# A change to a kernel

A Trainium2 kernel in raw Bass. Each change is traced through the code before it is run; then its result is given, and at the end why.

## The inputs

The reference program's inputs, by name, type and shape:

~~~text
x: float32 [3125, 64]
src: int32 [53125]
dst: int32 [53125]
edge_attr_16: float32 [53125, 16]
L0_gnn_W1: float32 [64, 64]
L0_gnn_b1: float32 [64]
L0_gnn_W2: float32 [64, 64]
L0_gnn_b2: float32 [64]
L0_gnn_gamma: float32 [64]
L0_gnn_beta: float32 [64]
L1_gnn_W1: float32 [64, 256]
L1_gnn_b1: float32 [256]
L1_gnn_W2: float32 [256, 256]
L1_gnn_b2: float32 [256]
L1_gnn_W3: float32 [256, 64]
L1_gnn_b3: float32 [64]
L2_gnn_enc_W: float32 [64, 64]
L2_gnn_enc_b: float32 [64]
L2_gnn_msg_W1: float32 [3, 144, 64]
L2_gnn_msg_b1: float32 [3, 64]
L2_gnn_msg_W2: float32 [3, 64, 64]
L2_gnn_msg_b2: float32 [3, 64]
L2_gnn_gru_Wih: float32 [3, 64, 192]
L2_gnn_gru_Whh: float32 [3, 64, 192]
L2_gnn_gru_bih: float32 [3, 192]
L2_gnn_gru_bhh: float32 [3, 192]
L2_gnn_ro_W1: float32 [64, 64]
L2_gnn_ro_b1: float32 [64]
L2_gnn_ro_W2: float32 [64, 64]
L2_gnn_ro_b2: float32 [64]
L3_gnn_W1: float32 [64, 64]
L3_gnn_a_src1: float32 [64]
L3_gnn_a_dst1: float32 [64]
L3_gnn_b1: float32 [64]
L3_gnn_W2: float32 [64, 64]
L3_gnn_a_src2: float32 [64]
L3_gnn_a_dst2: float32 [64]
L3_gnn_b2: float32 [64]
~~~

## The kernel

This version passes the check below. Parts that the changes do not touch are left out, as marked.

~~~python
from contextlib import ExitStack
import concourse.bass as bass
from concourse import mybir
F32 = mybir.dt.float32
I32 = mybir.dt.int32
I16 = mybir.dt.int16
BF16 = mybir.dt.bfloat16
F8 = mybir.dt.float8e4
F8_WIDE = mybir.dt.float8e5
ALU = mybir.AluOpType
ACT = mybir.ActivationFunctionType
AX = mybir.AxisListType
P = 128
N, E, D = 3125, 53125, 64
NT = -(-N // P)
NP = NT * P
COLS, GROUPS = 8, 4
# ... lines 18 to 22 left out
TRIPS = L // SPAN
RING, QRING, ERING = 8, 4, 4
W = D + 1
WG = D + 2
# ... lines 27 to 34 left out
NLAYER = 3
# ... lines 36 to 39 left out
PHASES = {
    "gin0": [("l0_carry", "V"), ("l0_T", "A"), ("l0_w1", "A"), ("l0_w2", "A"), ("l0_stats", "V")],
    "gin0_end": [("l0_bn", "A"), ("l0_back", "V")] + [("l0_" + n, w) for n, w in NORM],
    "gin1": [("l1_carry", "V"), ("l1_T", "A"), ("l1_w1a", "A"), ("l1_w1b", "A"), ("l1_w2a", "A"), ("l1_w2b", "A"),
# ... lines 44 to 46 left out
for _l in range(NLAYER):
    PHASES[f"gru{_l}"] = [(f"T{_l}", "A"), (f"agg{_l}", "A"), (f"rz{_l}", "A"),
                          (f"cell{_l}", "V"), (f"tanh{_l}", "A"), (f"state{_l}", "V")]
    PHASES[f"gru{_l}"] += ([(f"pq{_l + 1}", "V")] if _l < NLAYER - 1 else
                           [("ro1", "A"), ("l2_back", "V")] + [("l2_" + n, w) for n, w in NORM]
                           + [("gT0", "A"), ("gh0", "A")])
PHASES["gat0"] = [("gtop0", "V"), ("gexp0", "A"), ("gmix0", "V"), ("gT1", "A"), ("gh1", "A")]
PHASES["gat1"] = [("gtop1", "V"), ("gexp1", "A"), ("gmix1", "V")]
# ... lines 55 to 57 left out
def wave(phase):
    names = [name for name, _ in PHASES[phase]]
    return [(names[k], step - k) for step in range(NC + len(names) - 1) for k in reversed(range(len(names)))
            if 0 <= step - k < NC]
ORDER = [item for phase in PHASES for item in wave(phase)]
WHO = {name: who for stages in PHASES.values() for name, who in stages}
# ... lines 64 to 70 left out
class Pass:
# ... lines 72 to 91 left out
    def columns(self):
        return [j * COLS + COLS - h + x for h, js, _ in self.places() for j in js for x in range(h)]
# ... lines 94 to 100 left out
PASSES = ([Pass(0, HOT, lent=(2, 2, 1, 1)), Pass(1, HOT, fed=KEPT)]
          + [Pass(2 + l, HOT, fed=KEPT, lent=(2, 2, 1, 1)) for l in range(NLAYER)]
# ... lines 103 to 106 left out
BANKS_BEFORE = [sum(w.banks for w in PASSES[:k]) * TRIPS for k in range(len(PASSES) + 1)]
# ... lines 108 to 133 left out
        self.eng, self.sem, self.n = eng, sem, 0
    def link(self, ins):
        ins.then_inc(self.sem, 1)
        self.n += 1
        self.eng.wait_ge(self.sem, self.n)
# ... lines 139 to 142 left out
def build(nc, a, out):
    with ExitStack() as ctx:
# ... lines 145 to 147 left out
        def sem(name):
            return ctx.enter_context(nc.semaphore(name))
# ... lines 150 to 152 left out
        qtab = [dram(f"qtab{l}", (NP, D)) for l in range(NLAYER)]
# ... lines 154 to 164 left out
        FM = [big[:, PLACE[k] * NP:(PLACE[k] + 1) * NP] for k in range(8)]
# ... lines 166 to 174 left out
        yN = nodes[:, 0:NT * W].rearrange("p (t d) -> p t d", t=NT)
# ... lines 176 to 188 left out
        q_row = sb("q_row", [P, NLAYER, D])
# ... lines 190 to 196 left out
        first = sb("first", [P, NT])
# ... lines 198 to 240 left out
        centre = sb("centre", [D, D])
        off_mean = sb("off_mean", [P, 4])
        enc_w, enc_b = sb("enc_w", [D, P]), sb("enc_b", [P, 1])
        w_pq = sb("w_pq", [P, NLAYER, 2 * D])
        w_e = nodes[:, 0:NLAYER * D]
        w_e_parts = sb("w_e_parts", [P, 3, NLAYER * D], BF16)
        w_e_mix = sb("w_e_mix", [P, NLAYER * D], BF16)
        node_minus = sb("node_minus", [P, NT])
        b_pq = sb("b_pq", [P, NLAYER, 2 * D])
        w_m2 = sb("w_m2", [W, NLAYER, D])
        w_rz = sb("w_rz", [P, NLAYER, P])
        w_n = sb("w_n", [P, NLAYER, P])
        b_z, b_r = sb("b_z", [P, NLAYER, 2]), sb("b_r", [P, NLAYER, 2])
        b_n = sb("b_n", [P, NLAYER, 2])
# ... lines 255 to 274 left out
            home = edge_side[:] if way.k == 0 else beyond
            return home[:, 0:way.u * 3 * way.width].rearrange("p (u k d) -> p u k d", k=3, d=way.width)
        def rest_of(way):
            home = edge_side[:]
            return home[:, 0:NT * way.width].rearrange("p (t d) -> p t d", d=way.width)
        ef_raw = [edge_side[:, n * EIGHTH:(n + 1) * EIGHTH] for n in range(2)]
        ef_parts = ringE.rearrange("p s n -> p (s n)")[:, 0:3 * EIGHTH].rearrange("p (k n) -> p k n", k=3)
        zeros = gN.rearrange("p t d -> p (t d)")[:, 0:2 * L]
        dst_i = gN.rearrange("p t d -> p (t d)")[:, 2 * L:3 * L - 14].bitcast(I32)
        dst_tail = ad_e[:].rearrange("p l o -> p (l o)")[:, 0:14].bitcast(I32)
        ps = ctx.enter_context(nc.psum_tensor("ps", [P, 8, 512], F32))
        src_in, edges_in, x_in, weights_in = sem("src_in"), sem("edges_in"), sem("x_in"), sem("weights_in")
        hot_src_in, hot_src_made, hot_src_out = sem("hot_src_in"), sem("hot_src_made"), sem("hot_src_out")
        consts_made = sem("consts_made")
        zero_made, zeros_out = sem("zero_made"), sem("zeros_out")
        rows_ready, rows_in, rows_used = sem("rows_ready"), sem("rows_in"), sem("rows_used")
        first_ready, first_out, first_in = sem("first_ready"), sem("first_out"), sem("first_in")
        prep_done = sem("prep_done")
        pens_ready, pens_turned = sem("pens_ready"), sem("pens_turned")
        lasts_ready, lasts_turned = sem("lasts_ready"), sem("lasts_turned")
        filled, done_a, done_v = sem("filled"), sem("done_a"), sem("done_v")
        vchain = sem("vchain")
        split_ready = sem("split_ready")
        src_hot_in = [sem(f"src_hot_in{s}") for s in range(2)]
        hot_ready, hot_used = sem("hot_ready"), sem("hot_used")
        hot_kept, hot_fed = ([sem(f"{name}{q}") for q in range(len(TILES))] for name in ("hot_kept", "hot_fed"))
        gap_made, lent_ready = sem("gap_made"), sem("lent_ready")
        ef_raw_in, ef_split, ef_mix_out = [sem(f"ef_raw_in{n}") for n in range(2)], sem("ef_split"), sem("ef_mix_out")
        w_e_split, w_e_in = sem("w_e_split"), sem("w_e_in")
        bank_done, evicted, parts_used = sem("bank_done"), sem("evicted"), sem("parts_used")
        gathered = [sem(f"gathered{s}") for s in range(RING)]
        slot_open = [sem(f"slot_open{s}") for s in range(RING)]
        q_in = [sem(f"q_in{s}") for s in range(QRING)]
        ef_in = [sem(f"ef_in{s}") for s in range(ERING)]
        hot_ef_in = sem("hot_ef_in")
        edge_product, edge_added = sem("edge_product"), sem("edge_added")
        edge_summed, clipped = sem("edge_summed"), sem("clipped")
        summed = sem("summed")
        gap_ready, weighted = sem("gap_ready"), sem("weighted")
        sums_in = [sem(f"sums_in{c}") for c in range(NC)]
        table_out, qtable_out = sem("table_out"), sem("qtable_out")
        q_scattered, q_row_in = sem("q_scattered"), sem("q_row_in")
        adtab_out, ad_scattered = sem("adtab_out"), sem("ad_scattered")
        ad_row_in, ad_in = sem("ad_row_in"), sem("ad_in")
        maxima_ready, maxima_turned = sem("maxima_ready"), sem("maxima_turned")
        carries_ready, carries_turned = sem("carries_ready"), sem("carries_turned")
        tail_gap, tail_scale, tails_ready = sem("tail_gap"), sem("tail_scale"), sem("tails_ready")
        bn_scale_ready, bn_done = sem("bn_scale_ready"), sem("bn_done")
        spread_ready, spread_done = sem("spread_ready"), sem("spread_done")
        prep_filled, prep_drained = sem("prep_filled"), sem("prep_drained")
        deg_ready, carried, node_weighted, normed = sem("deg_ready"), sem("carried"), sem("node_weighted"), sem("normed")
        out_done = sem("out_done")
        OPEN = 8
        def done(name, c):
            return (done_a if WHO[name] == "A" else done_v), DONE_AT[name, c]
        src_d, dst_d, x_d, ef_d = a["src"], a["dst"], a["x"], a["edge_attr_16"]
        FILL = lambda name, c: (filled, FILLED_AT[name, c])
        STATE = FM[1][D:P]
        pq = FM[6].rearrange("p (t d) -> p t d", t=NT)
        turned = FM[2][:, 0:3 * D]
        enc_wide = FM[2][:, 3 * D:3 * D + P]
        before_part = FM[7][:, 0:NT * W].rearrange("p (t d) -> p t d", d=W)
        def narrow(t):
            return {"saturate": False} if t in KEPT_TILES else {}
        def rows_made(k, t):
            return slice(0, BESIDE.start if 2 <= k < 5 and t == NT - 1 else P)
        def chunk_of(table, c):
            return table.rearrange("(t p) d -> p t d", p=P)[:, tiles(c).start:tiles(c).stop]
        def chunk(x, c, width=D):
            return x[:, tiles(c).start:tiles(c).stop, 0:width]
        def rows_of(k, g):
            return ringG[:, slot_of(k, g), 0:COLS * PASSES[k].width]
        def last_row_of(k):
            w = PASSES[k].width
            return rows_of(k, NG - 1)[:, (COLS - 1) * w:]
        def last_row_wide(k):
            return ringG[:, slot_of(k, NG - 1), (COLS - 1) * D:COLS * D + 1]
        ef_raw_d = ef_d.rearrange("f (h x) -> (f h) x", h=8)
        def ef_mix_d(k):
            return ef_mix[k * EF:(k + 1) * EF].rearrange("f (h x) -> (f h) x", h=8)
        sums_g = sums[0:EP].rearrange("(p l) d -> p (l d)", p=P)
        sums_wg = sums_w[0:EP].rearrange("(p l) d -> p (l d)", p=P)
        q_g = q_at_start.rearrange("(p l) d -> p (l d)", p=P)
        ad_g = ad_at_start.rearrange("(p l) d -> p (l d)", p=P)
        wih, whh = (a[f"L2_gnn_gru_W{n}"].rearrange("l k n -> k l n") for n in ("ih", "hh"))
        bih, bhh = (a[f"L2_gnn_gru_b{n}"].rearrange("l (g d) -> d l g", g=3) for n in ("ih", "hh"))
        weight_loads = [
            (w01[:], a["L0_gnn_W1"]), (w02[:], a["L0_gnn_W2"]),
            (c0[:, 0:1], a["L0_gnn_b1"].unsqueeze(1)), (c0[:, 1:2], a["L0_gnn_b2"].unsqueeze(1)),
            (c0[:, 2:3], a["L0_gnn_gamma"].unsqueeze(1)), (c0[:, 3:4], a["L0_gnn_beta"].unsqueeze(1)),
            (w11[:], a["L1_gnn_W1"]), (w12[:], a["L1_gnn_W2"].rearrange("(k p) n -> p k n", p=P)),
            (w13[:], a["L1_gnn_W3"].rearrange("(k p) n -> p k n", p=P)),
            (c1[:, 0:1], a["L1_gnn_b1"][0:P].unsqueeze(1)), (c1[:, 1:2], a["L1_gnn_b1"][P:HID].unsqueeze(1)),
            (c1[:, 2:3], a["L1_gnn_b2"][0:P].unsqueeze(1)), (c1[:, 3:4], a["L1_gnn_b2"][P:HID].unsqueeze(1)),
            (enc_w[:, D:P], a["L2_gnn_enc_W"]), (enc_b[D:P], a["L2_gnn_enc_b"].unsqueeze(1)),
            (w_pq[D:P, :, 0:D], a["L2_gnn_msg_W1"][:, 0:D, :].rearrange("l k n -> k l n")),
            (w_pq[D:P, :, D:2 * D], a["L2_gnn_msg_W1"][:, D:2 * D, :].rearrange("l k n -> k l n")),
            (w_m2[0:D], a["L2_gnn_msg_W2"].rearrange("l k n -> k l n")),
# ... lines 373 to 382 left out
            (b_pq[:, :, D:2 * D], a["L2_gnn_msg_b1"].partition_broadcast(P)),
        ]
        for n in range(len(COMBOS)):
            weight_loads.append((w_e[n * EF:(n + 1) * EF].rearrange("k (l n) -> k l n", l=NLAYER),
# ... lines 387 to 400 left out
        def _(sp):
# ... lines 402 to 426 left out
            def load_hot_edges(l, i):
                k, way = 2 + l, PASSES[2 + l]
                if i:
                    sp.wait_ge(bank_done, BANKS_BEFORE[k] + i * way.banks)
# ... lines 431 to 469 left out
            def feed_piece(k, i, q):
                way, m = PASSES[k], k * TRIPS + i
                if i == 0:
                    sp.wait_ge(bank_done, BANKS_BEFORE[k])
                elif q < len(TILES) - 1:
                    sp.wait_ge(hot_used, (len(TILES) - 1) * (m - 1) + q + 1)
                else:
                    sp.wait_ge(bank_done, BANKS_BEFORE[k] + i * way.banks)
# ... lines 478 to 488 left out
            def store_features(n):
                sp.wait_ge(ef_split, n + 1)
                for k, (x, _) in enumerate(COMBOS):
# ... lines 492 to 504 left out
            sp.dma_start(first_d[0:NP].rearrange("(t p) o -> p (t o)", p=P), first[:]).then_inc(first_out, 16)
# ... lines 506 to 515 left out
            sp.wait_ge(w_e_split, 1)
            for k, (_, y) in enumerate(COMBOS):
                sp.dma_start(w_e_mix[k * EF:(k + 1) * EF], w_e_parts[k * EF:(k + 1) * EF, y]).then_inc(w_e_in, 16)
# ... lines 519 to 534 left out
            for l in range(NLAYER):
# ... lines 536 to 567 left out
            for c in range(NC):
                sp.wait_ge(normed, c + 1)
                t = range(tiles(c).start, min(tiles(c).stop, full))
                if len(t):
                    sp.dma_start(out[t.start * P:t.stop * P].rearrange("(t p) d -> p t d", p=P),
                                 yN[:, t.start:t.stop, 0:D]).then_inc(out_done, 16)
            sp.dma_start(out[full * P:N], yN[0:N - full * P, full, 0:D]).then_inc(out_done, 16)
            sp.wait_ge(out_done, 16 * (-(-full * P // CH) + 1))
        @block.gpsimd
        def _(pool):
# ... lines 578 to 623 left out
            for l in range(NLAYER):
# ... lines 625 to 644 left out
        def _(act):
            def evict(k, i, banks=None):
# ... lines 647 to 654 left out
                for b in banks:
                    n = min(2, way.u - 2 * b)
                    act.wait_ge(bank_done, BANKS_BEFORE[k] + i * way.banks + b + 1)
                    nc.scalar.copy(parts_of(way)[:, 2 * b:2 * b + n].rearrange("p u k d -> p u (k d)"),
                                   ps[:, b, :].rearrange("p (u x) -> p u x", u=2)[:, 0:n, 0:3 * way.width]
                                   ).then_inc(evicted, 1)
            gaps_made = [0]
            def make_lent(k, i, q):
# ... lines 663 to 665 left out
                if i == 0:
                    if q == 0 and k == 0:
                        act.wait_ge(split_ready, 1)
                    elif q == 0:
                        act.wait_ge(bank_done, BANKS_BEFORE[k])
# ... lines 671 to 673 left out
                else:
                    act.wait_ge(bank_done, BANKS_BEFORE[k] + i * way.banks)
# ... lines 676 to 732 left out
            def run_wave(phase, work):
                for name, c in wave(phase):
                    if WHO[name] == "A":
                        if is_filled(name):
                            act.wait_ge(*FILL(name, c))
                        work[name](c, cols(c)).then_inc(done_a, 1)
            def bank(c, lo=0, hi=D):
                n = cols(c)
                return ps[lo:hi, c, 0:n.stop - n.start]
            def turn_to(array, rows=D):
                return lambda c, n: drain(array[0:rows, n], bank(c, 0, rows), ACT.Copy)
# ... lines 744 to 753 left out
            def attention_table(c, n):
                nc.scalar.copy(chunk(gN, c, W), turned_banks(c, 0, W))
                nc.scalar.copy(chunk(adN, c, 2), turned_banks(c, W, WX))
                return nc.scalar.copy(chunk(yN, c), turned_banks(c, 1, W))
            act.sem_inc(evicted, OPEN)
# ... lines 759 to 773 left out
            act.wait_ge(prep_filled, 1)
            nc.scalar.copy(turned[:, 0:D], ps[:, 7, 0:D]).then_inc(prep_drained, 1)
            nc.scalar.copy(turned[0:D, D:3 * D], ps[0:D, 7, D:3 * D]).then_inc(prep_drained, 1)
            nc.scalar.activation(enc_wide[D:P], ident[D:P, :], ACT.Identity, bias=enc_b[D:P], scale=0.0
                                 ).then_inc(prep_drained, 1)
            act.wait_ge(prep_filled, 2)
            nc.scalar.copy(ew_pq[:], ps[0:D, 7, 3 * D:3 * D + P]).then_inc(prep_drained, 1)
# ... lines 781 to 783 left out
            run_wave("gin0", {
                "l0_T": turn_to(FM[0]),
                "l0_w1": lambda c, n: drain(FM[1][0:D, n], bank(c), ACT.Relu, c0[:, 0:1]),
                "l0_w2": lambda c, n: drain(FM[2][0:D, n], bank(c), ACT.Identity, c0[:, 1:2])})
# ... lines 788 to 790 left out
            run_wave("gin0_end", {
                "l0_bn": lambda c, n: nc.scalar.activation(FM[1][0:D, n], FM[2][0:D, n], ACT.Relu, bias=bn[:, 7:8],
                                                           scale=bn[:, 5:6]),
                "l0_std": std("l0_back")})
            act_pass(1)
            run_wave("gin1", {
                "l1_T": turn_to(FM[0]),
                "l1_w1a": lambda c, n: drain(FM[1][:, n], bank(c, 0, P), ACT.Relu, c1[:, 0:1]),
                "l1_w1b": lambda c, n: drain(FM[2][:, n], bank(c, 0, P), ACT.Relu, c1[:, 1:2]),
                "l1_w2a": lambda c, n: drain(FM[3][:, n], bank(c, 0, P), ACT.Relu, c1[:, 2:3]),
                "l1_w2b": lambda c, n: drain(FM[4][:, n], bank(c, 0, P), ACT.Relu, c1[:, 3:4]),
                "l1_std": std("l1_back"), "l2_T": turn_to(FM[0])})
            run_wave("enc", {"enc": lambda c, n: drain(STATE[:, n], bank(c, D, P), ACT.Identity, enc_b[D:P])})
            for l in range(NLAYER):
                act_pass(2 + l)
                def gates(c, n, l=l):
                    drain(FM[4][D:P, n], bank(c), ACT.Sigmoid, b_z[0:D, l, 0:1])
                    return drain(FM[3][D:P, n], bank(c, D, P), ACT.Sigmoid, b_r[D:P, l, 0:1])
# ... lines 809 to 811 left out
                run_wave(f"gru{l}", {
                    f"T{l}": turn_to(FM[0], W), f"agg{l}": lambda c, n: drain(FM[1][0:D, n], bank(c), ACT.Copy),
                    f"rz{l}": gates, f"tanh{l}": new_value,
                    "ro1": lambda c, n: drain(FM[2][0:W, n], bank(c, 0, W), ACT.Relu, c_ro[:, 0:1]),
                    "l2_std": std("l2_back"), "gT0": turn_to(FM[0]), "gh0": attention_table})
            for l in range(2):
# ... lines 818 to 829 left out
                run_wave(f"gat{l}", {
                    f"gexp{l}": node_weights,
                    "gT1": lambda c, n: drain(FM[0][0:D, n], bank(c), ACT.Relu, g_b0[:]), "gh1": attention_table})
# ... lines 833 to 835 left out
        def _(v):
# ... lines 837 to 844 left out
            def run_wave(phase, work):
                for name, c in wave(phase):
                    if WHO[name] == "V":
                        work[name](c).then_inc(done_v, 1)
                        v.wait_ge(*done(name, c))
            def split_table(k, table):
# ... lines 851 to 856 left out
                if 2 <= k < 5:
                    link(v.tensor_copy(split[BESIDE, NT - 1, :].rearrange("r (x d) -> r x d", x=3),
                                       w_e_parts[BESIDE, :, (k - 2) * D:(k - 1) * D]))
                v.tensor_copy(opener[:, 0:3 * w], split[:, FIRST_TILE]).then_inc(split_ready, 1)
                v.wait_ge(split_ready, k + 1)
            def start_piece(k, i, q):
# ... lines 863 to 867 left out
                if i == 0:
                    if q == 0 and k:
                        v.wait_ge(bank_done, BANKS_BEFORE[k])
# ... lines 871 to 874 left out
                else:
                    v.wait_ge(bank_done, BANKS_BEFORE[k] + i * way.banks)
# ... lines 877 to 890 left out
            def take_products(k, i):
                way, m, first_g = PASSES[k], k * TRIPS + i, i * GROUPS
                part, w, s0 = parts_of(way), way.width, slot_of(k, first_g)
                v.wait_ge(evicted, OPEN + BANKS_BEFORE[k] + (i + 1) * way.banks)
# ... lines 895 to 904 left out
            def running(k, g, u, source, before):
                now = source[:, u * D:(u + 1) * D]
                c = g * COLS + u
                return v.scalar_tensor_tensor(now, before if u == 0 else source[:, (u - 1) * D:u * D],
# ... lines 909 to 982 left out
            def attend_trip(l, i):
# ... lines 984 to 986 left out
                for j in range(GROUPS):
# ... lines 988 to 1004 left out
                    before = zero_row[:, 1:WG] if g == 0 else rows_of(k, g - 1)[:, (COLS - 1) * WG + 1:]
                    for u in range(COLS):
# ... lines 1007 to 1011 left out
                        ins = v.scalar_tensor_tensor(rows[:, u, 1:WG], before, expo[:, g % 2, 0, u:u + 1],
                                                     rows[:, u, 1:WG], ALU.mult, ALU.add)
                        before = rows[:, u, 1:WG]
# ... lines 1015 to 1025 left out
            def spread(c):
                t, y, sq = tiles(c), chunk(yN, c), chunk(gN, c)
                link(v.tensor_tensor(sq, y, y, ALU.mult))
                return v.tensor_reduce(stat[:, t.start:t.stop], sq, AX.X, ALU.add)
            def norm(prefix, dst):
                def go(c):
# ... lines 1032 to 1035 left out
                    return v.tensor_tensor(chunk(dst, c), chunk(yN, c), wide(r), ALU.mult)
                return go
            def back(name):
                def go(c):
                    v.wait_ge(*FILL(name, c))
                    link(v.tensor_tensor(chunk(yN, c), chunk(xN, c), banked(c), ALU.add))
                    return spread(c)
                return go
            def node_sums(name, k, extra):
                def go(c):
                    v.wait_ge(sums_in[c], 16 * len(tiles(c)) * (k + 1))
                    v.wait_ge(*FILL(name, c))
                    link(v.tensor_tensor(chunk(yN, c), chunk(gN, c), banked(c), ALU.add))
                    return extra(c)
                return go
            def add_x(c):
                return v.tensor_tensor(chunk(yN, c), chunk(yN, c), chunk(xN, c), ALU.add)
            def message_table(l):
                def go(c):
                    v.wait_ge(*FILL(f"pq{l}", c))
                    return v.tensor_tensor(chunk(pq, c, P), banked(c, P), b_pq[:, l, :].unsqueeze(1).to_broadcast(
# ... lines 1057 to 1061 left out
            link(v.memset(b_pq[:, :, 0:D], 0.0))
# ... lines 1063 to 1110 left out
                                     ALU.add, accum_out=count[:, t:t + 1]))
                v.tensor_copy(edge_row[:, t:t + 1], ps[:, 6 + t % 2, L:L + 1]).then_inc(rows_used, 1)
            for n in range(COUNT_TRIPS):
                pooled_trip(0, COUNT_FROM + n, lambda j: count_row(n * GROUPS + j))
            for t in range(COUNT_TRIPS * GROUPS, NT):
                count_row(t)
            v.wait_ge(rows_used, NT)
            v.scalar_tensor_tensor(first[:], edge_row[:], float(L), count[:], ALU.mult, ALU.add
                                   ).then_inc(first_ready, 1)
            v.wait_ge(pens_turned, 1)
            link(v.tensor_copy(pen_row[:, 0:P], ps[0:1, 7, 0:P]))
            v.tensor_scalar(last_row[:], pen_row[:, 1:P + 1], -1.0, None, ALU.is_lt).then_inc(lasts_ready, 1)
            v.wait_ge(lasts_turned, 1)
            link(v.tensor_copy(last_of[:], ps[:, 7, 0:1]))
            v.wait_ge(weights_in, 16 * len(weight_loads))
            link(v.tensor_scalar(centre[:], ident[0:D, 0:D], -1.0 / D, None, ALU.add))
            link(v.tensor_copy(gwx[:, :, 1:W], gw[:]))
            mean_out(w13[:])
            mean_out(b13[:])
            mean_out(ro2[:].unsqueeze(1))
            mean_out(gwx[:, 1:2, 1:W])
            mean_out(g_b1[:].unsqueeze(1))
            link(v.tensor_tensor(b_z[0:D, :, 0], b_z[0:D, :, 0], b_z[0:D, :, 1], ALU.add))
            link(v.tensor_tensor(b_r[D:P, :, 0], b_r[D:P, :, 0], b_r[D:P, :, 1], ALU.add))
            link(v.tensor_copy(w_e_parts[:, 0], w_e))
            link(v.tensor_tensor(w_e, w_e, w_e_parts[:, 0], ALU.subtract))
            link(v.tensor_copy(w_e_parts[:, 1], w_e))
            v.tensor_tensor(w_e_parts[:, 2], w_e, w_e_parts[:, 1], ALU.subtract).then_inc(w_e_split, 1)
            pooled_trip(0, 10)
            v.wait_ge(first_in, 48)
            link(v.tensor_tensor(has[:], nxt[:], first[:], ALU.is_gt))
            link(v.tensor_tensor(deg[:], nxt[:], first[:], ALU.subtract))
            link(v.tensor_scalar(no_edge[:], has[:], BIG, -BIG, ALU.mult, ALU.add))
            link(v.tensor_scalar(tmp[:], nxt[:], -1.0 - EP, None, ALU.add))
            link(v.tensor_tensor(tmp[:], tmp[:], has[:], ALU.mult))
            link(v.tensor_scalar(tmp[:], tmp[:], float(EP), None, ALU.add))
            link(v.tensor_copy(end_i[:], tmp[:]))
            link(v.tensor_scalar(tmp[:], has[:], float(-SKIP), float(SKIP), ALU.mult, ALU.add))
            link(v.tensor_tensor(tmp[:], tmp[:], first[:], ALU.add))
            link(v.tensor_copy(start_i[:], tmp[:]))
            pooled_trip(0, 11)
            link(v.tensor_scalar(FM[1], FM[1], tail[:, 0:1], None, ALU.is_le))
            v.scalar_tensor_tensor(spans[:], FM[6], tail[:, 1:2], FM[1], ALU.is_gt, ALU.mult).then_inc(prep_done, 1)
            pooled_trip(0, 12)
            def chunk_stats(c):
                mean_out(chunk(xN, c))
                v.wait_ge(*done("l0_w2", c))
                return v.bn_stats(bn_chunk[:, c, :], FM[2][0:D, c * CH:min(N, (c + 1) * CH)])
            v.wait_ge(prep_drained, 4)
            link(v.tensor_tensor(b_pq[:, 0, :], b_pq[:, 0, :], ps[:, 7, 3 * D + P:3 * D + 2 * P], ALU.add))
            run_wave("gin0", {"l0_carry": node_sums("l0_carry", 0, add_x), "l0_stats": chunk_stats})
            link(v.bn_aggr(bn[:, 0:2], bn_chunk[:].rearrange("p c s -> p (c s)")))
            v.sem_inc(bn_scale_ready, 1)
            v.wait_ge(bn_done, 1)
            link(v.reciprocal(bn[:, 4:5], bn[:, 3:4]))
            link(v.tensor_tensor(bn[:, 5:6], bn[:, 4:5], c0[:, 2:3], ALU.mult))
            link(v.tensor_tensor(bn[:, 6:7], bn[:, 0:1], bn[:, 5:6], ALU.mult))
            v.tensor_tensor(bn[:, 7:8], c0[:, 3:4], bn[:, 6:7], ALU.subtract).then_inc(bn_scale_ready, 1)
            run_wave("gin0_end", {"l0_back": back("l0_back"), "l0_norm": norm("l0", xN)})
            split_table(1, xN[:])
            make_unit(1, 0)
            make_unit(1, 1)
            for i in range(TRIPS):
                pooled_trip(1, i)
                if i < 8:
                    raw = ef_raw[i % 2]
                    v.wait_ge(ef_raw_in[i % 2], 16 * (i // 2 + 1))
                    if i:
                        v.wait_ge(ef_mix_out, 16 * len(COMBOS) * i)
                    link(v.tensor_copy(ef_parts[:, 0], raw))
                    link(v.tensor_tensor(raw, raw, ef_parts[:, 0], ALU.subtract))
                    link(v.tensor_copy(ef_parts[:, 1], raw))
                    v.tensor_tensor(ef_parts[:, 2], raw, ef_parts[:, 1], ALU.subtract).then_inc(ef_split, 1)
            v.wait_ge(table_out, 16 * NC)
            run_wave("gin1", {"l1_carry": node_sums("l1_carry", 1, add_x), "l1_back": back("l1_back"),
                              "l1_norm": norm("l1", xN), "pq0": message_table(0)})
            for l in range(NLAYER):
                split_table(2 + l, pq[:, :, 0:D])
                make_unit(2 + l, 0)
                v.wait_ge(q_row_in, 16 * (l + 1))
                v.wait_ge(q_in[0], 16 * (l * (NG // QRING) + 1))
                for u in range(COLS):
                    link(running(2 + l, 0, u, ringQ[:, 0, :], q_row[:, l, :]))
                make_unit(2 + l, 1)
                for i in range(TRIPS):
                    message_trip(l, i)
                if l == NLAYER - 1:
                    link(v.memset(gN[:, :, W:WG], 1.0))
                v.tensor_copy(gN[:, :, D], deg[:]).then_inc(deg_ready, 1)
                def cell(c, l=l):
                    v.wait_ge(*FILL(f"cell{l}", c))
                    v.wait_ge(*done(f"rz{l}", c))
                    n = cols(c)
                    w, x = n.stop - n.start, FM[5][D:P, n]
                    link(v.scalar_tensor_tensor(x, ps[D:P, c, 0:w], b_n[D:P, l, 1:2], FM[3][D:P, n], ALU.add,
                                                ALU.mult))
                    return v.tensor_tensor(x, x, ps[0:D, c, 0:w], ALU.add)
                def state(c, l=l):
                    v.wait_ge(*done(f"tanh{l}", c))
# ... lines 1210 to 1214 left out
                run_wave(f"gru{l}", {f"cell{l}": cell, f"state{l}": state, f"pq{l + 1}": message_table(l + 1),
                                     "l2_back": back("l2_back"), "l2_norm": norm("l2", xN)})
            for l in range(2):
# ... lines 1218 to 1234 left out
                link(v.tensor_copy(val_row[:], ps[0:1, 7, 0:P]))
                link(v.tensor_tensor_scan(car_row[:, 0], pen_row[:, 0:P], val_row[:], -BIG, ALU.add, ALU.max))
                v.tensor_tensor_scan(car_row[:, 1, ::-1], pen_row[:, 1:P + 1][:, ::-1], car_row[:, 0, ::-1], -BIG,
                                     ALU.add, ALU.max).then_inc(carries_ready, 1)
                v.wait_ge(carries_turned, l + 1)
                link(v.tensor_copy(tail_max[:, 0:1], ps[:, 7, 0:1]))
                v.tensor_tensor(tail_max[:, 1:2], running_max[:, L:L + 1], tail_max[:, 0:1], ALU.subtract
                                ).then_inc(tail_gap, 1)
                v.wait_ge(tail_scale, l + 1)
                link(v.tensor_scalar(tails[:, 0:W], last_row_of(k)[:, 1:WG], tail_max[:, 1:2], None, ALU.mult))
                link(v.tensor_tensor(tails[:, W:W + 1], tail_max[:, 0:1], last_of[:], ALU.mult))
                v.tensor_copy(tails[:, W + 1:W + 2], last_of[:]).then_inc(tails_ready, 1)
                v.wait_ge(carried, l + 1)
                spanned = ps[:].rearrange("p c n -> p (c n)").rearrange("p (t d) -> p t d", d=P)[:, 0:NT]
                link(v.tensor_scalar(beside_it, spanned[:, :, W + 1], BIG, -BIG, ALU.mult, ALU.add))
                link(v.tensor_tensor(beside_it, beside_it, spanned[:, :, W], ALU.add))
                link(v.tensor_tensor(top_beside[:], beside_it, itself, ALU.max))
                def node_maxima(c, k=k, own=own):
                    v.wait_ge(sums_in[c], 16 * len(tiles(c)) * (k + 1))
                    t = slice(tiles(c).start, tiles(c).stop)
                    link(v.tensor_tensor(own[:, t], no_edge[:, t], gN[:, t, 0], ALU.add))
                    link(v.tensor_tensor(top[:, t], own[:, t], top_beside[:, t], ALU.max))
                    return v.tensor_tensor(gap3[:, t], three[:, t], wide(top[:, t], 3), ALU.subtract)
                def attend(c, l=l):
                    v.wait_ge(*done(f"gexp{l}", c))
                    t = slice(tiles(c).start, tiles(c).stop)
                    y, rows = chunk(yN, c), gN[:, t, 1:WG]
                    link(v.tensor_tensor(rows, rows, wide(gap3[:, t, 0], W), ALU.mult))
                    link(v.tensor_tensor(rows, rows, before_part[:, t], ALU.add))
                    link(v.tensor_tensor(y, y, wide(gap3[:, t, 2]), ALU.mult))
                    link(v.tensor_tensor(y, y, gN[:, t, 1:W], ALU.add))
                    link(v.scalar_tensor_tensor(tmp[:, t], gN[:, t, W], 1e-16, gap3[:, t, 2], ALU.add, ALU.add))
                    link(v.reciprocal(tmp[:, t], tmp[:, t]))
                    if l == 0:
                        link(v.memset(gN[:, t, W:WG], 1.0))
                        return v.tensor_tensor(y, y, wide(tmp[:, t]), ALU.mult)
                    link(v.tensor_tensor(y, y, wide(tmp[:, t]), ALU.mult))
                    link(add_x(c))
                    return spread(c)
                run_wave(f"gat{l}", {f"gtop{l}": node_maxima, f"gmix{l}": attend})
            v.sem_inc(spread_ready, 1)
            v.wait_ge(spread_done, 1)
            link(v.reciprocal(rstd[:], rstd[:]))
            for c in range(NC):
                t = tiles(c)
                v.tensor_tensor(chunk(yN, c), chunk(yN, c), wide(rstd[:, t.start:t.stop]), ALU.mult).then_inc(normed, 1)
# ... lines 1281 to 1294 stand in the diff
                        mm = pe.matmul(ps[:, c, j * P:j * P + width], spans[:, t * P:(t + 1) * P], tails,
                                       start=True, stop=True)
                    return mm
                return go
            def turn(source, width=D):
                def go(c):
                    for j, t in enumerate(tiles(c)):
                        mm = pe.transpose(ps[0:width, c, j * P:(j + 1) * P], source[:, t, 0:width], ident[:])
                    return mm
                return go
            def gathered_turned(l):
                def go(c):
                    n = cols(c)
                    pe.wait_ge(sums_in[c], 16 * len(tiles(c)) * (3 + l))
                    pe.matmul(ps[0:W, c, 0:n.stop - n.start], last_row_wide(2 + l), spans[:, n], start=True, stop=False)
                    for j, t in enumerate(tiles(c)):
                        mm = pe.matmul(ps[0:W, c, j * P:(j + 1) * P], gN[:, t, 0:W], ident[:], start=False,
                                       stop=(t == tiles(c).stop - 1))
                    return mm
                return go
            def last_layer(c):
                m = len(tiles(c))
                pe.matmul(ps[:, c, :].rearrange("p (t d) -> p t d", d=P)[:, 0:m, 0:D], ones_row[:], b13[:, 0:m, :],
                          start=True, stop=False)
                for j, t in enumerate(tiles(c)):
                    for x in range(2):
                        mm = pe.matmul(ps[:, c, j * P:j * P + D], FM[3 + x][:, t * P:(t + 1) * P], w13[:, x, :],
                                       start=False, stop=(x == 1 and j == m - 1))
                return mm
            def product(pairs, rows=D):
                def go(c):
                    n = cols(c)
                    for q, (wt, x) in enumerate(pairs):
                        mm = pe.matmul(ps[0:rows, c, 0:n.stop - n.start], wt, x[:, n], start=(q == 0),
                                       stop=(q == len(pairs) - 1))
                    return mm
                return go
            def node_product(x, wt, width):
                def go(c):
                    for j, t in enumerate(tiles(c)):
                        mm = pe.matmul(ps[:, c, j * P:j * P + width], x[:, t * P:(t + 1) * P], wt, start=True,
                                       stop=True)
                    return mm
                return go
            def fetch_piece(k, at, q, first):
                way = PASSES[k]
# ... lines 1341 to 1351 left out
                for some in banks:
                    for t in TAKEN[q]:
                        for u in range(2 * some.start, min(way.u, 2 * some.stop)):
# ... lines 1355 to 1357 left out
                            if opens and not first:
                                pe.wait_ge(evicted, at(way.banks, OPEN + BANKS_BEFORE[k] - way.banks + b + 1))
# ... lines 1360 to 1369 left out
            def fetch_unit(k, at, first=False):
                for q in range(len(TILES)):
                    fetch_piece(k, at, q, first)
            def edge_products(l, s, bank, loaded, added, j):
# ... lines 1374 to 1376 left out
                for u in range(PASSES[2 + l].cold(j)):
                    mm = pe.matmul(ps[:, EBANK + bank, u * D:(u + 1) * D], ringE[:, s, u * P:(u + 1) * P],
                                   w_e_mix[:, l * D:(l + 1) * D], start=True, stop=True)
                mm.then_inc(edge_product, 1)
            def message_pass(l):
                k, loads = 2 + l, l * (NG // ERING)
                def single(g):
                    edge_products(l, g % ERING, g % 2, 16 * (loads + g // ERING + 1), l * NG + g - 1 if g >= 2 else None,
                                  g % GROUPS)
                for g in range(2):
                    single(g)
                fetch_unit(k, trip_of(0), True)
                with pe.Fori(1, TRIPS) as i:
                    for q in range(len(TILES)):
                        fetch_piece(k, trip_of(i), q, False)
                        edge_products(l, (q + 2) % ERING, q % 2, i * 16 + 16 * (loads + (q + 2) // ERING),
                                      i * GROUPS + (l * NG + q + 1 - GROUPS), (q + 2) % GROUPS)
                for g in range(NG - 2, NG):
                    single(g)
            pe.wait_ge(split_ready, 1)
            fetch_unit(0, trip_of(0), True)
            with pe.Fori(1, COUNT_FROM + 1) as i:
                fetch_unit(0, trip_of(i))
            pe.wait_ge(rows_ready, 1)
            def row_product(t):
                if t >= 2:
                    pe.wait_ge(rows_used, t - 1)
                pe.matmul(ps[:, 6 + t % 2, 0:L + 1], spans[:, t * P:(t + 1) * P], dst_f[:], start=True, stop=True
                          ).then_inc(rows_in, 1)
            for n in range(COUNT_TRIPS):
                for q in range(len(TILES)):
                    fetch_piece(0, trip_of(COUNT_FROM + 1 + n), q, False)
                    row_product(n * GROUPS + q)
            for t in range(COUNT_TRIPS * GROUPS, NT):
                row_product(t)
            pe.wait_ge(rows_used, NT)
            pe.wait_ge(pens_ready, 1)
            pe.transpose(ps[0:1, 7, 0:P], flag[:, 4:5], ident[:]).then_inc(pens_turned, 1)
            pe.wait_ge(lasts_ready, 1)
            pe.transpose(ps[:, 7, 0:1], last_row[:], ones[0:1, :]).then_inc(lasts_turned, 1)
            with pe.Fori(11, TRIPS) as i:
                fetch_unit(0, trip_of(i))
            pe.wait_ge(weights_in, 16 * len(weight_loads))
            pe.transpose(ps[:, 7, 0:D], enc_w[:], ident[0:D, 0:D])
            for l in range(2):
                mm = pe.transpose(ps[0:D, 7, (1 + l) * D:(2 + l) * D], gw[:, l, :], ident[0:D, 0:D])
            mm.then_inc(prep_filled, 1)
            pe.wait_ge(prep_drained, 3)
            at = 3 * D
            pe.matmul(ps[0:D, 7, at:at + P], turned[D:P, 0:D], w_pq[D:P, 0, :], start=True, stop=True)
            for l in range(2):
                pe.matmul(ps[0:D, 6, 4 * l:4 * l + 3], turned[0:D, (1 + l) * D:(2 + l) * D], g_a[:, l, :],
# ... lines 1429 to 1444 stand in the diff
                "l1_w2b": product([(w12[:, 0, P:HID], FM[1]), (w12[:, 1, P:HID], FM[2])], P),
                "l1_back": last_layer, "l2_T": turn(xN), "pq0": node_product(FM[0][0:D], ew_pq[:], 2 * D)})
            for c in range(NC):
                pe.wait_ge(*done("pq0", c))
            run_wave("enc", {"enc": product([(enc_w[:], FM[0][0:D])], P)})
            pe.wait_ge(*done("enc", NC - 1))
            for l in range(NLAYER):
                pe.wait_ge(split_ready, 3 + l)
# ... lines 1453 to 1458 stand in the diff
                        f"rz{l}": product([(w_rz[:, l, :], FM[1])], P), f"cell{l}": product([(w_n[:, l, :], FM[1])], P),
                        "ro1": product([(ro1[D:P], STATE)], W), "l2_back": node_product(FM[2][0:W], ro2[:], D),
                        "gT0": turn(xN), "gh0": node_product(FM[0][0:D], gwx[:, 0, :], WX)}
                if l < NLAYER - 1:
                    work[f"pq{l + 1}"] = node_product(STATE, w_pq[D:P, l + 1, :], 2 * D)
                run_wave(f"gru{l}", work)
            for l in range(2):
                k = 5 + l
                pe.wait_ge(split_ready, k + 1)
                fetch_unit(k, trip_of(0), True)
                with pe.Fori(1, TRIPS) as i:
                    fetch_unit(k, trip_of(i))
                pe.wait_ge(maxima_ready, l + 1)
                pe.transpose(ps[0:1, 7, 0:P], running_max[:, L:L + 1], ident[:]).then_inc(maxima_turned, 1)
                pe.wait_ge(carries_ready, l + 1)
                pe.transpose(ps[:, 7, 0:1], car_row[:, 1, :], ones[0:1, :]).then_inc(carries_turned, 1)
                pe.wait_ge(tails_ready, l + 1)
                for c in range(NC):
                    mm = carries(tails[:], W + 2)(c)
                mm.then_inc(carried, 1)
                run_wave(f"gat{l}", {"gT1": turn(yN), "gh1": node_product(FM[0][0:D], gwx[:, 1, :], WX)})
_LAID_OUT = ("x", "src", "dst", "edge_attr_16")
def kernel(**inputs):
    import numpy as np
    import concourse.bacc as bacc
    from concourse.bass_utils import run_bass_kernel_spmd as run
    nc = bacc.Bacc("TRN2", target_bir_lowering=False, num_devices=1)
    arrays = {k: np.ascontiguousarray(v) for k, v in inputs.items() if k not in _LAID_OUT}
    x, src, dst, ef = (np.asarray(inputs[k]) for k in _LAID_OUT)
    arrays["x"] = np.concatenate([x, np.zeros((NP - N, D), x.dtype)])
    arrays["src"] = np.concatenate([src, np.zeros(EP - E, src.dtype)]).reshape(P, L)
    arrays["dst"] = np.concatenate([dst, np.full(EP - E, N, dst.dtype)]).reshape(P, L)
    arrays["none"] = np.full((1, 1), -1, dst.dtype)
    by_trip = arrays["src"].T.reshape(TRIPS, SPAN, P)
    for n, hot in enumerate(HOT_SETS):
        order = next(way for way in PASSES if way.hot == hot).columns()
        arrays[f"hot_src{n}"] = np.ascontiguousarray(by_trip[:, order]).reshape(P, -1)
    padded = np.concatenate([ef, np.zeros((EP - E, EF), ef.dtype)]).reshape(P, L, EF)
    arrays["edge_attr_16"] = np.ascontiguousarray(padded.transpose(2, 1, 0)).reshape(EF, L * P)
    aps = {k: nc.dram_tensor(f"in_{k}", v.shape, mybir.dt.from_np(v.dtype), kind="ExternalInput").ap()
           for k, v in arrays.items()}
    out = nc.dram_tensor("out_nodes", (N, D), F32, kind="ExternalOutput").ap()
    build(nc, aps, out)
    r = run(nc, [{f"in_{k}": v for k, v in arrays.items()}], core_ids=[0])
    return r.results[0]["out_nodes"]
~~~

## The check

Each version is built for the chip and then run in the instruction-level simulator with its race detector on. The run must end, and the outputs must be finite and agree with the reference within bounds. A version can fail by a data race, a semaphore race, a deadlock, NaN or inf, wrong values, a read of memory that it has not written, or a refusal by the build. The simulator fills memory that was never written with NaN and refuses most reads of bytes that still belong to an earlier tile.

## Change 1, to the kernel above

~~~diff
--- before.py
+++ after.py
@@ -1281,14 +1281,32 @@
         @block.tensor
         def _(pe):
             pe.wait_ge(consts_made, 7)
-            def run_wave(phase, work):
-                names = [name for name, _ in PHASES[phase]]
+            def run_wave(phase, work, before=None, between=0):
+                names, first = [name for name, _ in PHASES[phase]], True
                 for name, c in wave(phase):
                     if is_filled(name):
                         k = names.index(name)
+                        if k and (between or before):
+                            idle_products(7, before if first and before else between)
+                            first = False
                         if k:
                             pe.wait_ge(*done(names[k - 1], c))
                         work[name](c).then_inc(filled, 1)
+            def idle_products(bank, number):
+                def ten():
+                    for _x in range(10):
+                        pe.matmul(ps[:, bank, 0:NLAYER * D], w_e_parts[:, 0, 0:P], w_e_parts[:, 0, :], start=True,
+                                  stop=True)
+                if number < 30:
+                    for _x in range(number):
+                        pe.matmul(ps[:, bank, 0:NLAYER * D], w_e_parts[:, 0, 0:P], w_e_parts[:, 0, :], start=True,
+                                  stop=True)
+                else:
+                    with pe.Fori(0, number // 10) as _:
+                        ten()
+            def to_wave(k, number):
+                pe.wait_ge(evicted, OPEN + BANKS_BEFORE[k + 1])
+                idle_products(5, number)
             def carries(tails, width=D):
                 def go(c):
                     for j, t in enumerate(tiles(c)):
@@ -1429,16 +1447,19 @@
                           start=True, stop=True)
             pe.matmul(ps[:, 7, at + P:at + 2 * P], enc_wide[D:P, :], w_pq[D:P, 0, :], start=True, stop=True
                       ).then_inc(prep_filled, 1)
+            pe.wait_ge(w_e_split, 1)
+            to_wave(0, 280)
             pe.wait_ge(summed, NG)
-            run_wave("gin0", {"l0_carry": carries(last_row_of(0)), "l0_T": turn(yN),
+            run_wave("gin0", before=110, between=6, work={"l0_carry": carries(last_row_of(0)), "l0_T": turn(yN),
                               "l0_w1": product([(w01[:], FM[0][0:D])]), "l0_w2": product([(w02[:], FM[1][0:D])])})
-            run_wave("gin0_end", {"l0_back": node_product(FM[1][0:D], centre[:], D)})
+            run_wave("gin0_end", before=20, between=6, work={"l0_back": node_product(FM[1][0:D], centre[:], D)})
             pe.wait_ge(split_ready, 2)
             fetch_unit(1, trip_of(0), True)
             with pe.Fori(1, TRIPS) as i:
                 fetch_unit(1, trip_of(i))
+            to_wave(1, 500)
             pe.wait_ge(summed, 2 * NG)
-            run_wave("gin1", {
+            run_wave("gin1", before=110, work={
                 "l1_carry": carries(last_row_of(1)), "l1_T": turn(yN),
                 "l1_w1a": product([(w11[:, 0:P], FM[0][0:D])], P), "l1_w1b": product([(w11[:, P:HID], FM[0][0:D])], P),
                 "l1_w2a": product([(w12[:, 0, 0:P], FM[1]), (w12[:, 1, 0:P], FM[2])], P),
@@ -1453,6 +1474,7 @@
                 if l == 0:
                     pe.wait_ge(w_e_in, 16 * len(COMBOS))
                 message_pass(l)
+                to_wave(2 + l, 260)
                 pe.wait_ge(summed, (3 + l) * NG)
                 pe.wait_ge(deg_ready, l + 1)
                 work = {f"T{l}": gathered_turned(l), f"agg{l}": product([(w_m2[:, l, :], FM[0][0:W])]),
~~~

### Trace

1. Hunks.
   - PE's `run_wave` gains `before`/`between`. For every filled stage with `k>0` it first issues `idle_products(7, …)`, which writes `ps[:, 7, 0:192]`.
   - `idle_products` reads `w_e_parts[:, 0, …]`, unrolled below 30 and in a `Fori` of tens otherwise.
   - `to_wave` waits on `evicted` and writes bank 5.
   - After the prep matmuls come a wait on `w_e_split`, `to_wave(0, 280)`, and waves gin0 (110, 6) and gin0_end (20, 6).
   - Pass 1 gets `to_wave(1, 500)` and gin1 `before=110`. Each message pass gets `to_wave(2 + l, 260)`.

2. Operand legality. `w_e_parts` is `[P, 3, 192]` BF16. The stationary slice `0:P` is 128 columns, and the moving operand and output are 192 columns, that is 768 bytes of fp32, inside one 2 KiB bank. Both operands are bf16 in SBUF and the output is PSUM. Each product has `start=True, stop=True`, so it leaves no open group. The counts 280, 110, 500 and 260 divide by ten; 20 and 6 take the unrolled branch. For gin1, `between` is 0 and later calls issue `range(0)`, which is nothing. These operands are legal.

3. Who writes `w_e_parts[:, 0]` before PE reads it? Vector does, in `link(v.tensor_copy(w_e_parts[:, 0], w_e))`, two linked steps before the instruction carrying `.then_inc(w_e_split, 1)`. PE now waits `w_e_split >= 1` before its first idle product. The printed later uses, in `split_table` and the SP store, are reads. That covers the SBUF side.

4. Can the new waits hang? `w_e_split` is raised before `pooled_trip(0, 10)` on Vector. That point needs `weights_in`, `pens_turned` and `lasts_turned`, and PE has already issued the two turns before `Fori(11, TRIPS)`. `evicted` at `OPEN + BANKS_BEFORE[1]` is the initial 8 plus one per bank over all trips of pass 0. PE has already issued all those fetches, and both prep fills precede the new wait. ACT's `act_pass(0)` call is not printed, but nothing it needs from PE in the printed lines is withheld. No cycle appears.

5. Bank 5 in `to_wave`. Is ACT still reading it? `evict` increments `evicted` on each copy out of `ps[:, b, :]`, and the wait is for the count of every bank of the pass. All such reads have completed. The edge products of the message passes go to `EBANK + bank`; its value is not printed, but the row products and the prep occupy banks 6 and 7 while fetches run, which fits banks 0 to 5 for fetching. Later chunk 5 of the wave writes bank 5 from PE itself, in queue order. The bank 5 writes are covered by `act.wait_ge(bank_done, …)` followed by `.then_inc(evicted, 1)`.

6. Is bank 7 free of wave chunks? `spanned` lays 25 tiles at 128 columns, four per bank, so chunks take banks 0 to 6. No wave stage reads bank 7. Readers outside the wave remain to be checked.

7. Who reads bank 7 last before gin0? PE's second prep fill writes columns 192:320 and 320:448 of bank 7, the latter by `pe.matmul(ps[:, 7, at + P:at + 2 * P], …)` with `.then_inc(prep_filled, 1)`. ACT copies 192:320 to `ew_pq` for the fourth `prep_drained`. Vector then executes `v.wait_ge(prep_drained, 4)` and `link(v.tensor_tensor(b_pq[:, 0, :], b_pq[:, 0, :], ps[:, 7, 3 * D + P:3 * D + 2 * P], ALU.add))`, reading 320:448 across all partitions.

8. What does PE wait on before its first bank 7 idle product? After the prep fill: `w_e_split >= 1`, `evicted`, `summed >= NG`. In the wave, step 0 is `l0_carry`, chunk 0, with `k = 0`: at most waits inside `carries`, whose printed body has none. Step 1 begins with `l0_T`, chunk 0, `k = 1`: `idle_products(7, 110)` is issued before `pe.wait_ge(*done(names[0], 0))`. So the first 110 products run ahead of the wave's first done wait.

9. Does `summed >= NG` order Vector's read? The increments of `summed` are in lines left out. Its NG-th value goes with the row sums of pass 0, whose last trip is `pooled_trip(0, 12)`. On Vector that call stands before the `b_pq` read, so the semaphore can reach NG before the read is issued. `w_e_split` is raised earlier still, and `evicted` comes from ACT copies that do not depend on this read. Nothing PE awaits follows the `b_pq` addition.

10. Was the old code ordered? PE's only write between `summed` and `done(l0_carry, 0)` was chunk 0 in bank 0. Vector increments done for `l0_carry` only in its own `run_wave`, after the linked `b_pq` addition. Any later PE write was therefore behind the bank 7 read. The change inserts the bank 7 writes in front of that wait.

11. Is it a conflict when the columns differ (0:192 against 320:448)? The Trainium skill's PSUM page states that TensorE writing and VectorE reading the same bank and quadrant at once collides, disjoint columns included, and that guarding must go by bank × quadrant. Both accesses span all four quadrants. In time the two are close: PE needs only four small carry products after `summed`, then issues 110 products, while Vector passes an already satisfied `prep_drained` wait and reads. Overlap is likely, not merely permitted. A detector that compares only bytes would miss it, and the values would stay intact.

12. Remaining places. The 6-product calls in gin0 come after PE has passed done waits, so they are behind the read. In gin0_end and gin1 no printed bank 7 reader is outstanding. The gru and gat waves keep `between=0` and `before=None`, so they issue no idle product; the bank 7 turns in the attention layers are untouched.

13. Weighing: the values written are never consumed and there is no hang. One fault is the unordered PE write to bank 7 at gin0's first `l0_T` against Vector's `b_pq` read of bank 7. The forecast is a race report as a PSUM bank conflict; the doubt is whether disjoint columns are reported.

Verdict before the run: it fails with a data race (chance of passing: 24 in 100).

### Result

The version failed with a data race.

~~~text
PsumBankConflict: PSUM bank conflict (core 0): PE WRITE(ps) and the earlier DVE READ(ps) both use PSUM bank 7, partitions 0-31, and nothing orders them: the earlier instruction is DVE instruction #818 and engine PE is only synchronized with DVE instructions through #817.
Prior Instruction I-16257 : DVE TensorTensor wait:S[prep_drained]>=4 out=[dt.float32@b_pq_set:[[384, 128], [1, 128]]] in=[dt.float32@b_pq_set:[[384, 128], [1, 128]], dt.float32@ps_set+3904:[[4096, 128], [1, 128]]] op=AluOpType.add  update:S[vchain]++1
Current Instruction I-32914 :  PE Matmult out=[dt.float32@ps_set+3584:[[4096, 128], [1, 192]]] in=[dt.bfloat16@w_e_parts_set:[[576, 128], [1, 192]], dt.bfloat16@w_e_parts_set:[[576, 128], [1, 128]]] start_tensor_calc=True stop_tensor_calc=True tile_size=(128, 128) tile_position=(0, 0) 
~~~

## Trying a fix

Step 9 found it: DVE #818, `I-16257`, is the `b_pq` addition reading bank 7. PE's `I-32914`, an idle product, knows DVE only through #817. The repair must carry that read's completion to PE before gin0; only this wave lacks it.

~~~diff
--- before.py
+++ after.py
@@ -323,4 +323,5 @@
         spread_ready, spread_done = sem("spread_ready"), sem("spread_done")
         prep_filled, prep_drained = sem("prep_filled"), sem("prep_drained")
+        b_pq_made = sem("b_pq_made")
         deg_ready, carried, node_weighted, normed = sem("deg_ready"), sem("carried"), sem("node_weighted"), sem("normed")
         out_done = sem("out_done")
@@ -1158,5 +1159,7 @@
                 return v.bn_stats(bn_chunk[:, c, :], FM[2][0:D, c * CH:min(N, (c + 1) * CH)])
             v.wait_ge(prep_drained, 4)
-            link(v.tensor_tensor(b_pq[:, 0, :], b_pq[:, 0, :], ps[:, 7, 3 * D + P:3 * D + 2 * P], ALU.add))
+            v.tensor_tensor(b_pq[:, 0, :], b_pq[:, 0, :], ps[:, 7, 3 * D + P:3 * D + 2 * P], ALU.add
+                            ).then_inc(b_pq_made, 1)
+            v.wait_ge(b_pq_made, 1)
             run_wave("gin0", {"l0_carry": node_sums("l0_carry", 0, add_x), "l0_stats": chunk_stats})
             link(v.bn_aggr(bn[:, 0:2], bn_chunk[:].rearrange("p c s -> p (c s)")))
@@ -1451,4 +1454,5 @@
             to_wave(0, 280)
             pe.wait_ge(summed, NG)
+            pe.wait_ge(b_pq_made, 1)
             run_wave("gin0", before=110, between=6, work={"l0_carry": carries(last_row_of(0)), "l0_T": turn(yN),
                               "l0_w1": product([(w01[:], FM[0][0:D])]), "l0_w2": product([(w02[:], FM[1][0:D])])})
~~~

The addition now raises `b_pq_made` on completion, and PE waits for it before any bank 7 idle product. Vector's earlier wait for `prep_drained` also covers ACT's printed bank 7 reads. No cycle appears, since PE issues both prep fills first. One more semaphore should fit. The remaining risk is the later `to_wave` calls in bank 5: `EBANK` is not printed, so a hidden edge-product reader could still surface. Chance of passing: 85 in 100.

The patched version passed the check.

The run confirms that PE's wait for `b_pq_made` closes the reported conflict, and the feared second fault in bank 5 does not show. The patched version was not run on a chip. The patch cures the fault: the wait stands after `to_wave(0, 280)`, so those bank 5 products keep their place, and PE's work from gin0's wave on is held until the `b_pq` read completes. The forecast's bank 5 doubt was a guess at left-out lines.

## Why change 1 failed

The Trainium skill's PSUM page gives the rule: a TensorE write and a VectorE read of one bank and quadrant at once collide, disjoint columns included. Before the change, PE's wait for `l0_carry` protected the read, since Vector reports that stage only after it. The page reports error 1004 and mostly wrong data for a colliding reader, so a chip run could go wrong on overlap, which was not tried.

The trace in hindsight. Steps 8 to 10 decided it.

Step 11 is false in "the values would stay intact": the PSUM page says colliding readers mostly get wrong data, so `b_pq` could be spoiled. Its "Overlap is likely" and its "already satisfied" for the `prep_drained` wait are unsupported, since no printed line or message gives the timing. Step 3 miscounts "two linked steps before": the copy stands three instructions before the increment, with two linked ones between. Step 1's "For every filled stage with `k>0`" leaves out the condition `between or before`, which step 12 takes into account.

Step 9 inferred the place of `summed` from left-out lines; the failing run bears out that no wait of PE covered the read. Step 13's doubt whether disjoint columns are reported is settled: they are, by bank and partitions.

To carry over. When a matmul is placed ahead of an existing PE wait, find the VectorE and ScalarE reads and writes of the PSUM bank and quadrants that it writes, and check that each is ordered before or after it, even for disjoint columns.
